# A change to a kernel

A Trainium2 kernel in raw Bass. Each change is traced through the code before it is run; then its result is given, and at the end why.

## The inputs

From the reference program:

~~~python
kernel_name = 'mk_flamingo_gated_d1_seqx_r8_4f330a'
~~~

The reference program's inputs, by name, type and shape:

~~~text
x: float32 [4, 256, 256]
ctx_1024: float32 [4, 64, 128]
mask_BxS2_bf1: bool [4, 64]
g_xattn: float32 [1]
g_ffn: float32 [1]
L0_xattn_Wq: float32 [256, 2048]
L0_xattn_Wk: float32 [128, 1024]
L0_xattn_Wv: float32 [128, 1024]
L0_xattn_Wo: float32 [2048, 256]
L0_ffn_gate_w: float32 [4, 256]
L0_ffn_w1: float32 [4, 512, 256]
L0_ffn_w3: float32 [4, 512, 256]
L0_ffn_w2: float32 [4, 256, 512]
L0_ffn_sw1: float32 [256, 256]
L0_ffn_sw3: float32 [256, 256]
L0_ffn_sw2: float32 [256, 256]
~~~

## The kernel

This version passes the check below. Parts that the changes do not touch are left out, as marked.

~~~python
import math
from contextlib import ExitStack
import concourse.bass as bass
from concourse import mybir
F32 = mybir.dt.float32
F32R = mybir.dt.float32r
BF16 = mybir.dt.bfloat16
I32 = mybir.dt.int32
U32 = mybir.dt.uint32
U8 = mybir.dt.uint8
ALU = mybir.AluOpType
ACT = mybir.ActivationFunctionType
AX = mybir.AxisListType
P = 128
NB, T, D = 4, 256, 256
S, DV = 64, 128
NH, NG, HD = 16, 8, 128
KD = D // P
NT = NB * T // P
TPB = T // P
NE, H, HS = 4, 512, 256
JE, JS = H // P, HS // P
# ... lines 23 to 25 left out
UPC = 2 * KD * P
FFC = UPC + D
REG = 2 * SW * KD
NBLK = 2 * NT + NE - 1
# ... lines 30 to 35 left out
HALVES = [(0, 4), (4, 8)]
GROUPS = [(0, 4), (4, 8)]
FIRST = (2 * 4 * P - NE * (P - 1) + P - 1) // P
def wait(eng, sem, n):
    if isinstance(n, int) and n <= 0:
        return
    eng.wait_ge(sem, n)
def build(nc, x, ctxT_kv0, mask, gates, kvq, wo, gwT, ffn, ident_c, before_c, out):
    with ExitStack() as ctx:
        def sb(name, shape, dt=F32):
            return ctx.enter_context(nc.sbuf_tensor(name, shape, dt))
        def sem(name):
            return ctx.enter_context(nc.semaphore(name))
        reg = sb("reg", [P, 2 * NB * REG], F32R)
        reg_at = nc.sbuf_base - 2 * NB * REG * 4
        def over(name, at, shape, dt):
            return nc.alloc_sbuf_tensor_at(name, shape, dt, offset=reg_at + at * 4)
        x_sb = sb("x_sb", [P, NT * D])
        xT_hi = sb("xT_hi", [P, KD, NT * P], F32R)
        xT_lo = sb("xT_lo", [P, KD, NT * P], F32R)
        PT_hi = sb("PT_hi", [P, NG, P], F32R)
        PT_lo = sb("PT_lo", [P, NG, P], F32R)
        w_hi = sb("w_hi", [P, JS, FFC], F32R)
        w_lo = sb("w_lo", [P, JS, FFC], F32R)
# ... lines 60 to 62 left out
        xn2 = sb("xn2", [P, 2, D])
        ident = sb("ident", [P, P])
        before = sb("before", [P, NE * NE])
# ... lines 66 to 72 left out
        tg = sb("tg", [P, 2])
        gw_sb = sb("gw_sb", [P, KD * NE])
        gw = sb("gw", [P, KD, 2 * NE], F32R)
# ... lines 76 to 91 left out
        logits = sb("logits", [P, NT, NE])
        lmax = sb("lmax", [P, NT])
        lsub = sb("lsub", [P, NT, NE])
# ... lines 95 to 97 left out
        gt = sb("gt", [P, NT, NE * NE])
        eq = sb("eq", [P, NT, NE * NE])
        rank = sb("rank", [P, NT, NE])
# ... lines 101 to 133 left out
        tok = sb("tok", [P, NBLK], U32)
        A_all = reg[:, 0:NB * REG].rearrange("p (b n) -> p b n", b=NB)
        VO_all = reg[:, NB * REG:].rearrange("p (b n) -> p b n", b=NB)
        A_hi = A_all[:, :, 0:2 * SW].rearrange("p b (k n) -> p k b n", k=KD)
        A_lo = A_all[:, :, 2 * SW:].rearrange("p b (k n) -> p k b n", k=KD)
        VO_hi = VO_all[:, :, 0:2 * SW].rearrange("p b (g n) -> p b g n", g=NG)
        VO_lo = VO_all[:, :, 2 * SW:].rearrange("p b (g n) -> p b g n", g=NG)
        WE = JE * FFC
        e_all = reg[:, 0:NE * 2 * WE].rearrange("p (e n) -> p e n", e=NE)
# ... lines 143 to 152 stand in the diff
        selw = sb("selw", [P, NT * NE, 3, NJ], BF16)
# ... lines 154 to 159 stand in the diff
        raw_wo = probs[:, 0, :].rearrange("p (s n) -> p s n", s=2)
        VT = probs[:, 1, 0:2 * NB * S].rearrange("p (s n) -> p s n", s=2)
        ctx_kv0 = probs[:, 1, 2 * NB * S:2 * NB * S + NB * S + 2 * HD]
# ... lines 163 to 165 left out
        mask_f = xn0[:, 0, :]
        first_tile = probs[:, 0, :].rearrange("p (a n) -> p a n", a=2)
        x2d = nc.dram_tensor("x2d", (NT * P, D), F32, kind="Internal").ap()
# ... lines 169 to 178 stand in the diff
        count_ps = [b[:, 64:64 + NE] for b in route_ps]
        tab_ps = bankR[:, 1, 128:128 + NE * 5 * NJ].rearrange("p (e v j) -> p e v j", e=NE, v=5)
        hid_ps = bankR[:, 0, :]
        ctx_ld, x_ld, const_ld = sem("ctx_ld"), sem("x_ld"), sem("const_ld")
        kvq_ld = [sem(f"kvq_ld{i}") for i in range(2)]
        wo_ld = [sem(f"wo_ld{i}") for i in range(2)]
        ffn_ld = [sem(f"ffn_ld{i}") for i in range(RS)]
        prep = sem("prep")
        onerow_ok, tg_ok, made_ok = sem("onerow_ok"), sem("tg_ok"), sem("made_ok")
        gwhi_ok, gwlo_ok = sem("gwhi_ok"), sem("gwlo_ok")
        kv_ps, k_hi, kv_sb = sem("kv_ps"), sem("k_hi"), sem("kv_sb")
        wq_hi, wq_lo = sem("wq_hi"), sem("wq_lo")
        a_ps, a_hi, a_lo = sem("a_ps"), sem("a_hi"), sem("a_lo")
        vo_ps, vo_hi, vo_lo = sem("vo_ps"), sem("vo_hi"), sem("vo_lo")
        st1, mv_ok, bias_ok, vare_ok, rstd_ok = sem("st1"), sem("mv_ok"), sem("bias_ok"), sem("vare_ok"), sem("rstd_ok")
        mrneg_ok, mhalf_ok = sem("mrneg_ok"), sem("mhalf_ok")
        xn_ok, xt_ps, xt_hi, xt_lo = sem("xn_ok"), sem("xt_ps"), sem("xt_hi"), sem("xt_lo")
        sc_half, mx_half, sub_half, exp_half = sem("sc_half"), sem("mx_half"), sem("sub_half"), sem("exp_half")
        sc_ps, mx_ok, sub_ok, exp_ok = sem("sc_ps"), sem("mx_ok"), sem("sub_ok"), sem("exp_ok")
        den_ok, rcp_ok, p_ok = sem("den_ok"), sem("rcp_ok"), sem("p_ok")
        pt_ps, pt_hi, pt_lo = sem("pt_ps"), sem("pt_hi"), sem("pt_lo")
        pv_ps, x1_ok, st2, mv2_ok = sem("pv_ps"), sem("x1_ok"), sem("st2"), sem("mv2_ok")
        vare2_ok, rstd2_ok, mrneg2_ok, xn2_ok = sem("vare2_ok"), sem("rstd2_ok"), sem("mrneg2_ok"), sem("xn2_ok")
        x2_ps, x2_hi, x2_lo = sem("x2_ps"), sem("x2_hi"), sem("x2_lo")
# ... lines 203 to 214 stand in the diff
        u_ps, h_silu, h_gate, h_ps, h_hi, h_lo, y_ps, y_ok, y_add = [sem(n) for n in (
            "u_ps", "h_silu", "h_gate", "h_ps", "h_hi", "h_lo", "y_ps", "y_ok", "y_add")]
        def split3(eng, acc, l_hi, l_lo, r_hi, r_lo, start, stop, **kw):
            eng.matmul(acc, l_hi, r_hi, start=start, stop=False, **kw)
            eng.matmul(acc, l_hi, r_lo, start=False, stop=False, **kw)
            return eng.matmul(acc, l_lo, r_hi, start=False, stop=stop, **kw)
        def by_head(ap):
            return ap.rearrange("p (h s) -> p h s", s=S)
        def xtile(n):
            return x_sb[:, bass.ds(n * D, D)]
        def cols(n):
            return slice(n * P, (n + 1) * P)
# ... lines 227 to 284 left out
        def _(pe):
# ... lines 286 to 295 left out
            def query_side(g, s):
                pe.wait_ge(kv_sb, g + 1)
                pe.wait_ge(wq_lo, g + 1)
                for hh in range(2):
                    wait(pe, a_lo, (g - 1) * 2 + hh + 1)
                    for k in range(KD):
                        c = hh * D + k * P
                        mm = split3(pe, bankQ[:, hh, k * D:(k + 1) * D], w_hi[:, s, c:c + P], w_lo[:, s, c:c + P],
                                    KT_hi[:, s, :], KT_lo[:, s, :], True, True)
                    mm.then_inc(a_ps, 1)
            def output_side(g, s, n):
                pe.wait_ge(wo_ld[s], (n + 1) * 16)
                for pair in range(2):
                    wait(pe, vo_lo, (g - 1) * 2 + pair + 1)
                    for r in range(2):
                        b = pair * 2 + r
                        for hh in range(2):
                            mm = pe.matmul(bankR[hh * S:(hh + 1) * S, pair, r * D:(r + 1) * D], VT[:, s, b * S:(b + 1) * S],
# ... lines 314 to 323 left out
            def turn_x(b):
                pe.wait_ge(xn_ok, (b + 1) * TPB)
                wait(pe, xt_lo, b)
                for par in range(TPB):
                    for k in range(KD):
                        c = (par * KD + k) * P
                        mm = pe.transpose(turn_ps[:, c:c + P], xn0[:, par, k * P:(k + 1) * P], ident[:, :])
                mm.then_inc(xt_ps, 1)
            def scores_half(n, hf):
# ... lines 333 to 336 left out
                for k in range(KD):
                    mm = split3(pe, acc, xT_hi[:, k, cols(n)], xT_lo[:, k, cols(n)],
# ... lines 339 to 346 left out
            def turn_p(n, q):
                if q == 0:
                    pe.wait_ge(p_ok, n + 1)
                for g in range(NG // 2):
                    c = (q * NG // 2 + g) * P
                    mm = pe.transpose(bankR[:, q, g * P:(g + 1) * P], probs[:, n % 2, c:c + P], ident[:, :])
                mm.then_inc(pt_ps, 1)
            def attend(n, q):
# ... lines 355 to 359 left out
                for g in range(q * NG // 2, (q + 1) * NG // 2):
                    mm = split3(pe, pv_acc[n], PT_hi[:, g, :], PT_lo[:, g, :], VO_hi[:, n // TPB, g, :], VO_lo[:, n // TPB, g, :],
                                g == 0, g == NG - 1)
                if q == 1:
                    mm.then_inc(pv_ps, 1)
            def attend_and_turn(n):
                for q in range(2):
                    attend(n, q)
                    if n + 1 < NT:
                        turn_p(n + 1, q)
                    if q == 0 and n >= 2:
# ... lines 371 to 408 stand in the diff
                pe.wait_ge(keep_ok, h + 1)
                if h == 0:
                    pe.wait_ge(made_ok, 2)
# ... lines 412 to 414 left out
                pe.matmul(place_ps[h][:, t0:t1, :], earlier[:, :], keep16[:, t0:t1, :], start=True, stop=False, skip_group_check=True)
                for t in range(t1 - 1):
                    a = max(t + 1, t0)
                    pe.matmul(place_ps[h][:, a:t1, :], ones16[:, :], keep16[:, t, :].unsqueeze(1).to_broadcast([P, t1 - a, NE]),
                              start=False, stop=t == t1 - 2, skip_group_check=True)
                for t in range(t1):
                    mm = pe.matmul(count_ps[h], ones16[:, :], keep16[:, t, :], start=False, stop=t == t1 - 1, skip_group_check=True)
                mm.then_inc(place_done, 1)
            def token_table(h):
                pe.wait_ge(sel_ok, h + 1)
                if h == 0:
                    pe.wait_ge(pt_lo, 2 * NT)
                else:
                    pe.wait_ge(wgt_ok, 1)
                for t in range(GROUPS[h][1]):
                    for e in range(NE):
                        mm = pe.matmul(tab_ps[:, e, 0:2, :], spot[:, t * NE + e, :], sel[:, t * NE + e, :, :],
                                       start=t + e == 0, stop=t == GROUPS[h][1] - 1, skip_group_check=True)
                mm.then_inc(tok_ps, 1)
            def weight_table(h):
# ... lines 435 to 439 left out
                for t in range(GROUPS[h][1]):
                    for e in range(NE):
                        mm = pe.matmul(tab_ps[:, e, 2:5, :], spot[:, t * NE + e, :], selw[:, t * NE + e, :, :],
                                       start=t + e == 0, stop=t == GROUPS[h][1] - 1, skip_group_check=True)
                mm.then_inc(wgt_ps, 1)
            def turn_block(i):
                pe.wait_ge(gx_ld[i % 4], 16 * (i // 4 + 1))
                if i == 0:
                    pe.wait_ge(lg_rd, NT)
                wait(pe, g_lo, i)
                for k in range(KD):
                    mm = pe.transpose(turn_ps[:, k * P:(k + 1) * P], x_blk[:, i % 4, k * P:(k + 1) * P], ident[:, :])
                mm.then_inc(g_ps, 1)
            def expert_of(i):
                if i in (0, FIRST):
                    pe.wait_ge(list_ok, 1 if i == 0 else 2)
                return pe.value_load(exp_of[0:1, i:i + 1], min_val=0, max_val=NE - 1)
            def up_block(i, e, between):
# ... lines 458 to 464 stand in the diff
                    for k in range(KD):
                        o = (mat * KD + k) * P
                        mm = split3(pe, up_ps[i % 2][:, mat, :], gT_hi[:, i % 2, k * P:(k + 1) * P], gT_lo[:, i % 2, k * P:(k + 1) * P],
                                    hi[:, :, o:o + P], lo[:, :, o:o + P], k == 0, k == KD - 1)
                        if mat + k == 0:
                            between()
                    mm.then_inc(u_ps, 1)
            def turn_hidden(i):
                pe.wait_ge(h_gate, i + 1)
                wait(pe, h_lo, i)
                for j in range(JE):
                    mm = pe.transpose(hid_ps[:, j * P:(j + 1) * P], hid_f[:, i % 2, j * P:(j + 1) * P], ident[:, :])
                mm.then_inc(h_ps, 1)
            def down_block(i, e):
# ... lines 479 to 482 left out
                for j in range(JE):
                    o = slice(j * P, (j + 1) * P)
                    mm = split3(pe, y_acc, hT_hi[:, i % 2, o], hT_lo[:, i % 2, o], hi[:, j, UPC:FFC], lo[:, j, UPC:FFC],
# ... lines 486 to 520 left out
            turn_x2(0)
            pe.wait_ge(gwlo_ok, 1)
            for n in range(2, 5):
                scores(n + 3)
                attend_and_turn(n)
                turn_x2(n - 1)
            attend_and_turn(5)
            attend(6, 0)
            turn_x2(4)
# ... lines 530 to 583 stand in the diff
                if i + 1 < NBLK:
# ... lines 585 to 590 stand in the diff
                    weight_table(1)
            turn_hidden(NBLK - 1)
            down_block(NBLK - 1, e[NBLK - 1])
        @block.scalar
        def _(act):
            def split_wq(g, s, n):
                act.wait_ge(kvq_ld[s], (n + 1) * 16)
                wait(act, a_ps, (g - 1) * 2)
                act.copy(w_hi[:, s, 0:2 * D], raw_kvq[:, s, 2 * HD:KVQ]).then_inc(wq_hi, 1)
# ... lines 600 to 622 left out
            def normal_x(b):
                wait(act, xt_ps, b)
                for n in range(b * TPB, (b + 1) * TPB):
                    act.activation(xn0[:, n % TPB, :], xtile(n), ACT.Identity, bias=mrneg[:, n:n + 1],
                                   scale=rstd[:, n:n + 1]).then_inc(xn_ok, 1)
# ... lines 628 to 631 left out
            def exponent(n):
                act.wait_ge(sub_ok, n + 1)
                act.activation(probs[:, n % 2, :], probs[:, n % 2, :], ACT.Exp, scale=SCALE).then_inc(exp_ok, 1)
            def split_p(n, q):
                act.wait_ge(pt_ps, n * 2 + q + 1)
                act.copy(PT_hi[:, q * NG // 2:(q + 1) * NG // 2, :],
                         bankR[:, q, :].rearrange("p (g n) -> p g n", n=P)).then_inc(pt_hi, 1)
            def normal_x2(n):
                act.wait_ge(mrneg2_ok, n + 1)
                if n >= 2:
                    act.wait_ge(x2_ps, n - 1)
                    act.wait_ge(x2_st[n % 2], 16 * (n // 2))
# ... lines 644 to 650 stand in the diff
                if m < JS:
                    act.wait_ge(a_ps, 2 * NG)
                    to = w_hi[:, m, :]
                else:
                    e, j = divmod(m - JS, JE)
                    act.wait_ge(*((sc_ps, 2 * TPB + e * TPB) if e < NE - 1 else (pv_ps, 2 * TPB)))
                    if e == NE - 2:
# ... lines 658 to 685 stand in the diff
                if i in (0, FIRST):
                    act.wait_ge(list_ok, 1 if i == 0 else 2)
                    act.wait_ge(tokt_ok, 1 if i == 0 else 2)
                c = act.value_load(col[0:1, i:i + 1], min_val=0, max_val=(NE * NJ if i < FIRST else NCOL) - 1)
                act.copy(tok[:, i:i + 1], tok_tab[:, bass.ds(c, 1)]).then_inc(tok_ok, 1)
                return c
            def out_block(i, c):
                act.wait_ge(y_ps, i + 1)
                if i in (0, FIRST):
                    act.wait_ge(wgt_ok, 1 if i == 0 else 2)
                wait(act, y_add, 16 * (i - 3))
                act.activation(y_blk[:, i % 4, :], y_acc, ACT.Copy,
                               scale=(wgt_first if i < FIRST else wgt_tab)[:, bass.ds(c, 1)]).then_inc(y_ok, 1)
# ... lines 699 to 741 left out
            for n in range(2, 5):
# ... lines 743 to 746 left out
                normal_x2(n - 1)
                split_w(2 * n + 3)
                split_p(n + 1, 0)
            split_p(5, 1)
            split_x2(3)
            exponent(7)
            split_p(6, 0)
            normal_x2(4)
            split_p(6, 1)
            split_w(12)
            split_p(7, 0)
# ... lines 758 to 796 stand in the diff
                if i > 0:
# ... lines 798 to 805 stand in the diff
                if i == 2:
                    c.append(tokens_of(FIRST + 1))
            split_hidden(NBLK - 1)
            out_block(NBLK - 1, c[NBLK - 1])
        @block.vector
        def _(dve):
            def split_kv(g, s):
                dve.wait_ge(k_hi, g + 1)
                dve.tensor_tensor(KT_lo[:, s, :], bankP[:, s, 0:NB * S], KT_hi[:, s, :].bitcast(F32), ALU.subtract)
                wait(dve, vo_ps, (g - 1) * 2)
                dve.tensor_copy(VT[:, s, :], bankP[:, s, NB * S:]).then_inc(kv_sb, 1)
# ... lines 817 to 868 left out
            def finish_x(h):
                t0, t1 = HALVES[h]
# ... lines 871 to 877 left out
            def split_p(n, q):
                dve.wait_ge(pt_hi, n * 2 + q + 1)
                o = slice(q * NG // 2, (q + 1) * NG // 2)
                dve.tensor_tensor(PT_lo[:, o, :], bankR[:, q, :].rearrange("p (g n) -> p g n", n=P),
                                  PT_hi[:, o, :].bitcast(F32), ALU.subtract).then_inc(pt_lo, 1)
            def add_attention(n):
                dve.wait_ge(pv_ps, n + 1)
                b = n // TPB
                dve.scalar_tensor_tensor(xtile(n), pv_acc[n], tga[:, b:b + 1], xtile(n), ALU.mult, ALU.add).then_inc(x1_ok, 1)
            def statistics(n):
                dve.wait_ge(x1_ok, n + 1)
                dve.bn_stats(stats2[:, n * 6:n * 6 + 6], xtile(n)).then_inc(st2, 1)
            def aggregate(n):
                dve.wait_ge(st2, n + 1)
# ... lines 892 to 944 stand in the diff
                dve.wait_ge(route, k + 1)
                dve.tensor_scalar(slot[:, a:z], place[:, a:z], P - 1, None, ALU.bitwise_and).then_inc(route, 1)
# ... lines 947 to 953 stand in the diff
                a, z = GROUPS[h][0] * NE, GROUPS[h][1] * NE
# ... lines 955 to 968 stand in the diff
                dve.reciprocal(lrcp[:, t0:t1], lsum[:, t0:t1]).then_inc(wpart, 1)
                dve.wait_ge(wpart, k + 2)
                dve.tensor_tensor(lexp[:, t0:t1, :], lexp[:, t0:t1, :], lrcp[:, t0:t1].unsqueeze(2).to_broadcast([P, t1 - t0, NE]),
                                  ALU.mult).then_inc(wpart, 1)
                dve.wait_ge(wpart, k + 3)
                dve.tensor_tensor(comb[:, a:z].rearrange("p (t e) -> p t e", e=NE), lexp[:, t0:t1, :], keep[:, t0:t1, :],
                                  ALU.mult).then_inc(wpart, 1)
                dve.wait_ge(wpart, k + 4)
                dve.tensor_copy(val[:, a:z, 2], comb[:, a:z]).then_inc(wpart, 1)
                dve.wait_ge(wpart, k + 5)
                dve.tensor_tensor(cres[:, a:z], comb[:, a:z], val[:, a:z, 2], ALU.subtract).then_inc(comb_ok, 1)
                dve.wait_ge(comb_ok, h * 3 + 1)
                dve.tensor_copy(val[:, a:z, 3], cres[:, a:z]).then_inc(comb_ok, 1)
                dve.wait_ge(comb_ok, h * 3 + 2)
                dve.tensor_tensor(val[:, a:z, 4], cres[:, a:z], val[:, a:z, 3], ALU.subtract).then_inc(comb_ok, 1)
                dve.wait_ge(comb_ok, h * 3 + 3)
                dve.tensor_tensor(selw[:, a:z, :, :], hit[:, a:z, :].unsqueeze(2).to_broadcast([P, n, 3, NJ]),
                                  val[:, a:z, 2:5].unsqueeze(3).to_broadcast([P, n, 3, NJ]), ALU.mult).then_inc(selw_ok, 1)
            def list_first():
                dve.wait_ge(settled, 1)
                dve.tensor_scalar(nblk[:, :], count_i[:, :], 7, None, ALU.logical_shift_right).then_inc(lists, 1)
                dve.wait_ge(lists, 1)
                dve.tensor_tensor_scan(blk_end[:, 1:], ones4[:, :], nblk[:, :], 0.0, ALU.mult, ALU.add).then_inc(lists, 1)
                dve.wait_ge(lists, 2)
                dve.tensor_scalar(full_end[:, 1:], blk_end[:, 1:], float(FIRST), None, ALU.min).then_inc(lists, 1)
                dve.wait_ge(lists, 3)
                dve.tensor_tensor(taken[:, 0:NE], full_end[:, 1:], full_end[:, 0:NE], ALU.subtract).then_inc(lists, 1)
                dve.tensor_tensor(past[:, 0:FIRST, :], iota_i[:, 0:FIRST].unsqueeze(2).to_broadcast([P, FIRST, NE]),
                                  full_end[:, 1:].unsqueeze(1).to_broadcast([P, FIRST, NE]), ALU.is_ge).then_inc(lists, 1)
                dve.wait_ge(lists, 4)
                dve.tensor_scalar(skip[:, :], taken[:, 0:NE], -1.0, float(NJ), ALU.mult, ALU.add).then_inc(lists, 1)
                dve.tensor_tensor(ahead[:, :], taken[:, 1:], taken[:, 0:NE], ALU.subtract).then_inc(lists, 1)
                list_end(0, FIRST, 0.0, 7)
# ... lines 1002 to 1025 left out
            def read_tokens(h):
                dve.wait_ge(tok_ps, h + 1)
                with nc.allow_low_precision("small whole numbers"):
                    dve.tensor_reduce(tok_tab[:, 0:NE * NJ].rearrange("p (e j) -> p e j", e=NE),
                                      tab_ps[:, :, 0:2, :].rearrange("p e v j -> p e j v"), AX.X, ALU.add).then_inc(tokt_ok, 1)
                dve.wait_ge(tokt_ok, h + 1)
# ... lines 1032 to 1114 left out
            for n in range(2, 6):
# ... lines 1116 to 1120 left out
                aggregate(n - 1)
# ... lines 1122 to 1125 left out
                read_logits(n - 2)
                split_p(n + 1, 0)
            add_attention(5)
            split_p(6, 1)
            statistics(5)
            aggregate(5)
# ... lines 1132 to 1192 stand in the diff
                    read_weights(1)
            split_hidden(NBLK - 1)
        @block.gpsimd
        def _(pool):
            def split_wq(g, s):
                pool.wait_ge(wq_hi, g + 1)
                pool.tensor_tensor(w_lo[:, s, 0:2 * D], raw_kvq[:, s, 2 * HD:KVQ], w_hi[:, s, 0:2 * D].bitcast(F32),
                                   ALU.subtract).then_inc(wq_lo, 1)
            def finish_x(h):
                t0, t1 = HALVES[h]
# ... lines 1203 to 1210 left out
            def scale_x2(n):
# ... lines 1212 to 1216 left out
                pool.tensor_scalar(mrneg2[:, n:n + 1], mv2[:, n * 2:n * 2 + 1], -1.0, rstd2[:, n:n + 1], ALU.mult, ALU.mult).then_inc(mrneg2_ok, 1)
            def split_w(m):
                pool.wait_ge(wf_hi, m + 1)
                if m < JS:
                    lo, hi = w_lo[:, m, :], w_hi[:, m, :]
                else:
                    e, j = divmod(m - JS, JE)
                    lo, hi = (w[:, e, j * FFC:(j + 1) * FFC] for w in (e_lo, e_hi))
                pool.tensor_tensor(lo, raw[:, (m + 2) % RS, :], hi.bitcast(F32), ALU.subtract).then_inc(wf_lo, 1)
            def raise_e(h):
                t0, t1 = GROUPS[h]
# ... lines 1228 to 1236 stand in the diff
                        pool.wait_ge(x2_st[s], 32 if i == 0 else 64)
                pool.wait_ge(tok_ok, i + 1)
                wait(pool, g_ps, i - 3)
                pool.indirect_dma_start(out=x_blk[:, i % 4, :], out_offset=None, in_=x2d[:, :],
                                        in_offset=bass.IndirectOffsetOnAxis(ap=tok[:, i:i + 1], axis=0),
                                        bounds_check=NT * P - 1).then_inc(gx_ld[i % 4], 16)
            def scatter(i):
# ... lines 1244 to 1246 left out
                wait(pool, y_add, 16 * i)
# ... lines 1248 to 1279 left out
            for n in range(2, 5):
                split_w(2 * n + 1)
                scale_x2(n - 1)
                split_w(2 * n + 2)
                normal_p(n + 2)
            split_w(11)
            scale_x2(4)
            normal_p(7)
            split_w(12)
            scale_x2(5)
            split_w(13)
            scale_x2(6)
            split_w(14)
            scale_x2(7)
# ... lines 1294 to 1306 stand in the diff
                    gather(i + FIRST)
def kernel(x, ctx_1024, mask_BxS2_bf1, g_xattn, g_ffn, L0_xattn_Wq, L0_xattn_Wk, L0_xattn_Wv, L0_xattn_Wo,
           L0_ffn_gate_w, L0_ffn_w1, L0_ffn_w3, L0_ffn_w2, L0_ffn_sw1, L0_ffn_sw3, L0_ffn_sw2):
# ... lines 1310 to 1316 left out
    wqT = a(L0_xattn_Wq).reshape(D, NG, 2, HD).transpose(1, 3, 2, 0).reshape(NG, HD, 2 * D)
# ... lines 1318 to 1339 left out
    for name, v in arrays.items():
        v = np.ascontiguousarray(v)
        feed[f"{name}_dram"] = v
        args.append(nc.dram_tensor(f"{name}_dram", v.shape, _mybir.dt.from_np(v.dtype), kind="ExternalInput").ap())
# ... lines 1344 to 1347 left out
~~~

## The check

Each version is built for the chip and then run in the instruction-level simulator with its race detector on. The run must end, and the outputs must be finite and agree with the reference within bounds. A version can fail by a data race, a semaphore race, a deadlock, NaN or inf, wrong values, a read of memory that it has not written, or a refusal by the build. The simulator fills memory that was never written with NaN and refuses most reads of bytes that still belong to an earlier tile. The race detector takes semaphore waits and drains, with what follows from them, as order. Queue order serves between TensorE's matmuls and transposes, except in the row-tile case below; on another engine it does not order a compute instruction's write after an earlier compute instruction's read, whatever the distance. It also counts as data races, when nothing orders them, two engines on one PSUM bank and 32-partition quadrant, reads included; two matmuls from different row tiles of one tiling mode into one bank and quadrant; and two Pool instructions in which different Q7 cores both read or both write the same 16 partitions, the cores being counted from each operand's start partition. A wait on an engine's compute instruction covers its earlier compute instructions. Most reads of SBUF or PSUM bytes last written under another tensor's name are refused, padding included.

## Change 1, to the kernel above

~~~diff
--- before.py
+++ after.py
@@ -143,10 +143,7 @@
         e_hi, e_lo = e_all[:, :, 0:WE], e_all[:, :, WE:]
         SP2, SP3 = (NB + 2) * REG, (NB + 3) * REG
         spot = over("spot", SP2, [P, NT * NE, P], BF16)
-        s_hid = over("s_hid", SP2 + 2048, [P, 2, HS], F32)
-        s_y = over("s_y", SP2 + 2560, [P, 2, D], F32)
-        sT_hi = over("sT_hi", SP2 + 3072, [P, 2, HS], F32R)
-        sT_lo = over("sT_lo", SP2 + 3584, [P, 2, HS], F32R)
+        sT = [over("sT_first", SP3, [P, 2, JS, 4 * P], F32R), over("sT_rest", SP2 + 2048, [P, 2, JS, 4 * P], F32R)]
         hT = over("hT", SP3, [P, 2, 2, H], F32R)
         hT_hi, hT_lo = hT[:, :, 0, :], hT[:, :, 1, :]
         sel = nc.alloc_sbuf_tensor_at("sel", [P, NT * NE, 2, NJ], BF16, offset=bias_at)
@@ -154,6 +151,7 @@
         gT_hi = over("gT_hi", SP3 + 2048, [P, 2, KD * P], F32R)
         gT_lo = over("gT_lo", SP3 + 2560, [P, 2, KD * P], F32R)
         hid_f = over("hid_f", SP3 + 3072, [P, 2, H], F32)
+        s_hid = hid_f
         x_blk = probs[:, 0, :].rearrange("p (s n) -> p s n", s=4)
         y_blk = probs[:, 1, :].rearrange("p (s n) -> p s n", s=4)
         raw_kvq = raw
@@ -169,10 +167,11 @@
         bankP, bankQ, bankR, bankS = [ctx.enter_context(nc.psum_tensor(f"bank{c}", [P, 2, 512], F32)) for c in "PQRS"]
         scores_ps = [bankP, bankQ]
         up_ps = [bankP, bankQ]
-        su_ps = [bankP[:, 0, :], bankP[:, 1, :]]
-        sh_ps, sd_ps = bankQ[:, 0, 0:HS], bankQ[:, 1, 0:D]
+        su_ps = [(bankP[:, 0, :], bankP[:, 1, :]), (bankQ[:, 0, :], bankR[:, 0, :])]
         turn_ps = bankS[:, 0, :]
         y_acc = bankS[:, 1, 0:D]
+        sd_ps = [bankQ[:, 1, 0:D], y_acc]
+        x2t_ps = [bankS[:, int(n == NT - 2), 0:D] for n in range(NT)]
         pv_acc = [{NT - 3: bankP[:, 0, 0:D], NT - 2: bankP[:, 1, 0:D]}.get(n, y_acc) for n in range(NT)]
         route_ps = [bankQ[:, 1, :], bankR[:, 1, :]]
         place_ps = [b[:, 0:NT * NE].rearrange("p (t e) -> p t e", e=NE) for b in route_ps]
@@ -203,12 +202,12 @@
         x2_st = [sem(f"x2_st{i}") for i in range(2)]
         wf_hi, wf_lo = sem("wf_hi"), sem("wf_lo")
         lg_ps, lg_rd = sem("lg_ps"), sem("lg_rd")
+        largest = sem("largest")
         lsub_ok, lexp_ok, keep_ok, place_done = sem("lsub_ok"), sem("lexp_ok"), sem("keep_ok"), sem("place_done")
         lists, route, spot_ok, sel_ok, comb_ok, wpart = sem("lists"), sem("route"), sem("spot_ok"), sem("sel_ok"), sem("comb_ok"), sem("wpart")
         selw_ok, tok_ps, wgt_ps, settled, list_ok = sem("selw_ok"), sem("tok_ps"), sem("wgt_ps"), sem("settled"), sem("list_ok")
         tokt_ok, wgt_ok, tok_ok = sem("tokt_ok"), sem("wgt_ok"), sem("tok_ok")
-        s_up, s_silu, s_gate, s_ps, s_hi, s_lo, s_dn, s_out = [sem(n) for n in (
-            "s_up", "s_silu", "s_gate", "s_ps", "s_hi", "s_lo", "s_dn", "s_out")]
+        s_up, s_silu, s_gate, s_hi, s_lo, s_dn = [sem(n) for n in ("s_up", "s_silu", "s_gate", "s_hi", "s_lo", "s_dn")]
         xf_ok, base_st = sem("xf_ok"), sem("base_st")
         gx_ld = [sem(f"gx_ld{i}") for i in range(4)]
         g_ps, g_hi, g_lo = sem("g_ps"), sem("g_hi"), sem("g_lo")
@@ -371,38 +370,39 @@
                         gate_logits(n - 2)
             def turn_x2(n):
                 pe.wait_ge(xn2_ok, n + 1)
-                wait(pe, lg_rd, n)
+                if n == NT - 2:
+                    pe.wait_ge(x1_ok, NT)
+                else:
+                    wait(pe, lg_rd, min(n, NT - 2))
                 for k in range(KD):
-                    mm = pe.transpose(turn_ps[:, k * P:(k + 1) * P], xn2[:, n % 2, k * P:(k + 1) * P], ident[:, :])
+                    mm = pe.transpose(x2t_ps[n][:, k * P:(k + 1) * P], xn2[:, n % 2, k * P:(k + 1) * P], ident[:, :])
                 mm.then_inc(x2_ps, 1)
             def gate_logits(n):
                 pe.wait_ge(x2_lo, n + 1)
                 for k in range(KD):
                     for i, half in enumerate((xT_hi, xT_lo)):
-                        mm = pe.matmul(turn_ps[:, 0:2 * NE], half[:, k, cols(n)], gw[:, k, :], start=k + i == 0, stop=k + i == KD)
+                        mm = pe.matmul(x2t_ps[n][:, 0:2 * NE], half[:, k, cols(n)], gw[:, k, :], start=k + i == 0, stop=k + i == KD)
                 mm.then_inc(lg_ps, 1)
-            def shared_up(n):
-                pe.wait_ge(x2_lo, n + 1)
-                wait(pe, s_gate, n - 1)
-                mats = "p s (m k n) -> p k m s n"
+            def shared_up(u, mat):
+                hf, j = divmod(u, JS)
+                t = slice(hf * 4 * P, (hf + 1) * 4 * P)
+                pe.wait_ge(x2_lo, 4 * hf + 4)
+                wait(pe, s_gate, u - 1)
                 for k in range(KD):
-                    mm = split3(pe, su_ps[n % 2], xT_hi[:, k, cols(n)], xT_lo[:, k, cols(n)],
-                                w_hi[:, :, 0:UPC].rearrange(mats, m=2, k=KD)[:, k], w_lo[:, :, 0:UPC].rearrange(mats, m=2, k=KD)[:, k],
-                                k == 0, k == KD - 1)
+                    c = slice((mat * KD + k) * P, (mat * KD + k + 1) * P)
+                    mm = split3(pe, su_ps[j][mat], w_hi[:, j, c], w_lo[:, j, c], xT_hi[:, k, t], xT_lo[:, k, t], k == 0, k == KD - 1)
                 mm.then_inc(s_up, 1)
-            def shared_turn(n):
-                pe.wait_ge(s_gate, n + 1)
-                wait(pe, s_lo, n)
+            def shared_down(n):
+                hf = n // 4
+                pe.wait_ge(s_lo, JS * (hf + 1))
+                wait(pe, xf_ok, n - 1)
+                if n == 0:
+                    pe.wait_ge(settled, 1)
+                if n == 1:
+                    pe.wait_ge(lg_rd, NT - 1)
                 for j in range(JS):
-                    mm = pe.transpose(sh_ps[:, j * P:(j + 1) * P], s_hid[:, n % 2, j * P:(j + 1) * P], ident[:, :])
-                mm.then_inc(s_ps, 1)
-            def shared_down(n):
-                pe.wait_ge(s_lo, n + 1)
-                wait(pe, s_out, n)
-                for j in range(JS):
-                    o = slice(j * P, (j + 1) * P)
-                    mm = split3(pe, sd_ps, sT_hi[:, n % 2, o], sT_lo[:, n % 2, o], w_hi[:, j, UPC:FFC], w_lo[:, j, UPC:FFC],
-                                j == 0, j == JS - 1)
+                    mm = split3(pe, sd_ps[n % 2], sT[hf][:, 0, j, cols(n % 4)], sT[hf][:, 1, j, cols(n % 4)],
+                                w_hi[:, j, UPC:FFC], w_lo[:, j, UPC:FFC], j == 0, j == JS - 1)
                 mm.then_inc(s_dn, 1)
             def places(h):
                 t0, t1 = GROUPS[h]
@@ -458,7 +458,7 @@
                 pe.wait_ge(g_lo, i + 1)
                 wait(pe, h_gate, i - 1)
                 if i == 0:
-                    pe.wait_ge(s_gate, NT)
+                    pe.wait_ge(s_gate, 2 * JS)
                 hi = e_hi[:, bass.ds(e, 1), :].rearrange("p a (j c) -> p (a j) c", c=FFC)
                 lo = e_lo[:, bass.ds(e, 1), :].rearrange("p a (j c) -> p (a j) c", c=FFC)
                 for mat in range(2):
@@ -530,54 +530,43 @@
             turn_p(7, 0)
             attend(6, 1)
             turn_p(7, 1)
+            gate_logits(4)
             attend(7, 0)
-            gate_logits(4)
+            turn_x2(5)
             attend(7, 1)
-            turn_x2(5)
             pe.wait_ge(wf_lo, JS)
-            pe.wait_ge(x1_ok, NT - 2)
-            shared_up(0)
+            pe.wait_ge(x1_ok, NT - 1)
+            shared_up(0, 0)
             places(0)
+            shared_up(0, 1)
             gate_logits(5)
-            pe.wait_ge(x1_ok, NT - 1)
-            shared_up(1)
             turn_x2(6)
-            shared_turn(0)
-            shared_up(2)
+            pe.wait_ge(pt_lo, 2 * NT)
+            shared_up(1, 0)
+            turn_x2(7)
+            shared_up(1, 1)
             gate_logits(6)
-            shared_turn(1)
-            pe.wait_ge(settled, 1)
-            shared_down(0)
-            shared_up(3)
-            turn_x2(7)
-            shared_turn(2)
-            shared_down(1)
+            shared_up(2, 0)
+            shared_up(2, 1)
             gate_logits(7)
             token_table(0)
-            shared_up(4)
-            shared_turn(3)
+            shared_down(0)
+            shared_down(1)
+            shared_up(3, 0)
+            shared_up(3, 1)
             shared_down(2)
-            shared_up(5)
-            shared_turn(4)
             shared_down(3)
-            shared_up(6)
-            shared_turn(5)
+            e = [expert_of(0)]
             shared_down(4)
-            shared_up(7)
-            shared_turn(6)
             shared_down(5)
-            e = [expert_of(0)]
+            shared_down(6)
             turn_block(0)
-            shared_turn(7)
-            shared_down(6)
             pe.wait_ge(wf_lo, NM)
             for i in range(NBLK):
                 if i + 1 < NBLK:
                     turn_block(i + 1)
                 if i == 1:
-                    pe.wait_ge(s_out, NT)
-                if i == 2:
-                    token_table(1)
+                    pe.wait_ge(xf_ok, NT)
                 up_block(i, e[i], lambda: turn_hidden(i - 1) if i > 0 else shared_down(7))
                 if i == 0:
                     places(1)
@@ -585,6 +574,8 @@
                     e.append(expert_of(i + 1))
                 if i == 1:
                     weight_table(0)
+                if i == 2:
+                    token_table(1)
                 if i > 0:
                     down_block(i - 1, e[i - 1])
                 if i == 5:
@@ -644,7 +635,7 @@
                 act.activation(xn2[:, n % 2, :], xtile(n), ACT.Identity, bias=mrneg2[:, n:n + 1], scale=rstd2[:, n:n + 1]).then_inc(xn2_ok, 1)
             def split_x2(n):
                 act.wait_ge(x2_ps, n + 1)
-                act.copy(xT_hi[:, :, cols(n)], turn_ps[:, 0:D].rearrange("p (k n) -> p k n", k=KD)).then_inc(x2_hi, 1)
+                act.copy(xT_hi[:, :, cols(n)], x2t_ps[n].rearrange("p (k n) -> p k n", k=KD)).then_inc(x2_hi, 1)
             def split_w(m):
                 s = (m + 2) % RS
                 act.wait_ge(ffn_ld[s], (m // RS + 1) * 16)
@@ -658,28 +649,29 @@
                         act.wait_ge(pv_ps, TPB)
                     to = e_hi[:, e, j * FFC:(j + 1) * FFC]
                 act.copy(to, raw[:, s, :]).then_inc(wf_hi, 1)
-            def shared_silu(n):
-                act.wait_ge(s_up, n + 1)
-                wait(act, s_ps, n - 1)
-                act.activation(s_hid[:, n % 2, :], su_ps[n % 2][:, 0:HS], ACT.Silu).then_inc(s_silu, 1)
-            def shared_split(n):
-                act.wait_ge(s_ps, n + 1)
-                wait(act, s_dn, n - 1)
-                act.copy(sT_hi[:, n % 2, :], sh_ps).then_inc(s_hi, 1)
-            def shared_out(n):
-                act.wait_ge(s_dn, n + 1)
-                wait(act, xf_ok, n - 1)
-                act.activation(s_y[:, n % 2, :], sd_ps, ACT.Copy, scale=tg[:, 1:2]).then_inc(s_out, 1)
+            def shared_silu(u):
+                act.wait_ge(s_up, 2 * u + 1)
+                if u == 0:
+                    act.wait_ge(pv_ps, NT)
+                wait(act, s_lo, u - 1)
+                act.activation(s_hid[:, u % 2, :], su_ps[u % JS][0], ACT.Silu).then_inc(s_silu, 1)
+            def shared_split(u):
+                act.wait_ge(s_gate, u + 1)
+                act.copy(sT[u // JS][:, 0, u % JS, :], s_hid[:, u % 2, :]).then_inc(s_hi, 1)
             def split_block(i):
                 act.wait_ge(g_ps, i + 1)
                 wait(act, u_ps, 2 * (i - 1))
                 act.copy(gT_hi[:, i % 2, :], turn_ps[:, 0:D]).then_inc(g_hi, 1)
             def silu_block(i):
                 act.wait_ge(u_ps, 2 * i + 1)
+                if i == 0:
+                    act.wait_ge(s_lo, 2 * JS)
                 wait(act, h_ps, i - 1)
                 act.activation(hid_f[:, i % 2, :], up_ps[i % 2][:, 0, :], ACT.Silu).then_inc(h_silu, 1)
             def split_hidden(i):
                 act.wait_ge(h_ps, i + 1)
+                if i == 0:
+                    act.wait_ge(s_dn, NT)
                 wait(act, y_ps, i - 1)
                 act.copy(hT_hi[:, i % 2, :], hid_ps).then_inc(h_hi, 1)
             def tokens_of(i):
@@ -758,39 +750,34 @@
             split_x2(4)
             split_w(13)
             split_p(7, 1)
+            normal_x2(5)
+            split_w(14)
+            split_x2(5)
             act.wait_ge(lsub_ok, 1)
             t1 = GROUPS[0][1]
             act.activation(lexp[:, 0:t1, :], lsub[:, 0:t1, :], ACT.Exp).then_inc(lexp_ok, 1)
             act.activation(warm[:, :], mhalf[:, 0:1], ACT.Silu)
-            normal_x2(5)
-            split_w(14)
-            split_x2(5)
+            normal_x2(6)
             shared_silu(0)
             split_w(15)
-            normal_x2(6)
-            shared_silu(1)
+            split_w(16)
+            normal_x2(7)
             split_x2(6)
             shared_split(0)
-            normal_x2(7)
+            split_x2(7)
+            shared_silu(1)
+            split_w(17)
+            shared_split(1)
             shared_silu(2)
-            shared_split(1)
-            split_w(16)
-            shared_out(0)
+            shared_split(2)
+            c = [tokens_of(0)]
             shared_silu(3)
-            split_x2(7)
-            shared_split(2)
-            split_w(17)
-            c = []
-            for n in range(4, NT):
-                shared_out(n - 3)
-                shared_silu(n)
-                shared_split(n - 1)
-                for i in range(max(2 * n - 9, 0), min(2 * n - 7, FIRST)):
-                    c.append(tokens_of(i))
-            shared_out(NT - 3)
+            c.append(tokens_of(1))
+            shared_split(3)
+            for i in range(2, FIRST - 1):
+                c.append(tokens_of(i))
             split_block(0)
-            shared_split(NT - 1)
-            shared_out(NT - 2)
+            c.append(tokens_of(FIRST - 1))
             for i in range(NBLK):
                 if i + 1 < NBLK:
                     split_block(i + 1)
@@ -798,8 +785,6 @@
                     split_hidden(i - 1)
                 if i > 1 and i + FIRST - 1 - (i == 2) < NBLK:
                     c.append(tokens_of(i + FIRST - 1 - (i == 2)))
-                if i == 0:
-                    shared_out(NT - 1)
                 silu_block(i)
                 if i > 0:
                     out_block(i - 1, c[i - 1])
@@ -892,53 +877,62 @@
                 dve.bn_aggr(mv2[:, n * 2:n * 2 + 2], stats2[:, n * 6:n * 6 + 6]).then_inc(mv2_ok, 1)
             def split_x2(n):
                 dve.wait_ge(x2_hi, n + 1)
-                dve.tensor_tensor(xT_lo[:, :, cols(n)], turn_ps[:, 0:D].rearrange("p (k n) -> p k n", k=KD),
+                dve.tensor_tensor(xT_lo[:, :, cols(n)], x2t_ps[n].rearrange("p (k n) -> p k n", k=KD),
                                   xT_hi[:, :, cols(n)].bitcast(F32), ALU.subtract).then_inc(x2_lo, 1)
             def read_logits(n):
                 dve.wait_ge(lg_ps, n + 1)
-                dve.tensor_reduce(logits[:, n, :], turn_ps[:, 0:2 * NE].rearrange("p (i e) -> p e i", i=2), AX.X, ALU.add).then_inc(lg_rd, 1)
-            def shared_gate(n):
-                dve.wait_ge(s_silu, n + 1)
-                dve.tensor_tensor(s_hid[:, n % 2, :], su_ps[n % 2][:, HS:2 * HS], s_hid[:, n % 2, :], ALU.mult).then_inc(s_gate, 1)
-            def shared_split(n):
-                dve.wait_ge(s_hi, n + 1)
-                dve.tensor_tensor(sT_lo[:, n % 2, :], sh_ps, sT_hi[:, n % 2, :].bitcast(F32), ALU.subtract).then_inc(s_lo, 1)
+                dve.tensor_reduce(logits[:, n, :], x2t_ps[n][:, 0:2 * NE].rearrange("p (i e) -> p e i", i=2), AX.X, ALU.add).then_inc(lg_rd, 1)
+            def shared_gate(u):
+                dve.wait_ge(s_silu, u + 1)
+                dve.wait_ge(s_up, 2 * u + 2)
+                dve.tensor_tensor(s_hid[:, u % 2, :], su_ps[u % JS][1], s_hid[:, u % 2, :], ALU.mult).then_inc(s_gate, 1)
+            def shared_split(u):
+                dve.wait_ge(s_hi, u + 1)
+                dve.tensor_tensor(sT[u // JS][:, 1, u % JS, :], s_hid[:, u % 2, :],
+                                  sT[u // JS][:, 0, u % JS, :].bitcast(F32), ALU.subtract).then_inc(s_lo, 1)
+            def add_shared(n):
+                dve.wait_ge(s_dn, n + 1)
+                dve.scalar_tensor_tensor(xtile(n), sd_ps[n % 2], tg[:, 1:2], xtile(n), ALU.mult, ALU.add).then_inc(xf_ok, 1)
+            def below_largest(h):
+                t0, t1 = GROUPS[h]
+                lg = logits[:, t0:t1, :]
+                dve.wait_ge(lg_rd, t1)
+                dve.tensor_reduce(lmax[:, t0:t1], lg, AX.X, ALU.max).then_inc(largest, 1)
+                dve.wait_ge(largest, h + 1)
+                dve.tensor_tensor(lsub[:, t0:t1, :], lg, lmax[:, t0:t1].unsqueeze(2).to_broadcast([P, t1 - t0, NE]),
+                                  ALU.subtract).then_inc(lsub_ok, 1)
             def choose(h):
                 t0, t1 = GROUPS[h]
-                k, nt = h * 10, t1 - t0
+                k, nt = h * 9, t1 - t0
                 lg = logits[:, t0:t1, :]
                 def pairs(ap):
                     return ap[:, t0:t1, :].rearrange("p t (e j) -> p t e j", e=NE)
                 dve.wait_ge(lg_rd, t1)
                 dve.wait_ge(made_ok, 2)
-                dve.tensor_reduce(lmax[:, t0:t1], lg, AX.X, ALU.max).then_inc(route, 1)
                 dve.tensor_tensor(pairs(gt), lg.unsqueeze(2).to_broadcast([P, nt, NE, NE]),
                                   lg.unsqueeze(3).to_broadcast([P, nt, NE, NE]), ALU.is_gt).then_inc(route, 1)
                 dve.tensor_tensor(pairs(eq), lg.unsqueeze(2).to_broadcast([P, nt, NE, NE]),
                                   lg.unsqueeze(3).to_broadcast([P, nt, NE, NE]), ALU.is_equal).then_inc(route, 1)
-                dve.wait_ge(route, k + 1)
-                dve.tensor_tensor(lsub[:, t0:t1, :], lg, lmax[:, t0:t1].unsqueeze(2).to_broadcast([P, nt, NE]),
-                                  ALU.subtract).then_inc(lsub_ok, 1)
-                dve.wait_ge(route, k + 3)
+                dve.wait_ge(route, k + 2)
                 dve.tensor_tensor(eq[:, t0:t1, :], eq[:, t0:t1, :], before[:, :].unsqueeze(1).to_broadcast([P, nt, NE * NE]),
                                   ALU.mult).then_inc(route, 1)
+                dve.wait_ge(route, k + 3)
+                dve.tensor_tensor(gt[:, t0:t1, :], gt[:, t0:t1, :], eq[:, t0:t1, :], ALU.add).then_inc(route, 1)
                 dve.wait_ge(route, k + 4)
-                dve.tensor_tensor(gt[:, t0:t1, :], gt[:, t0:t1, :], eq[:, t0:t1, :], ALU.add).then_inc(route, 1)
+                dve.tensor_reduce(rank[:, t0:t1, :], pairs(gt), AX.X, ALU.add).then_inc(route, 1)
                 dve.wait_ge(route, k + 5)
-                dve.tensor_reduce(rank[:, t0:t1, :], pairs(gt), AX.X, ALU.add).then_inc(route, 1)
-                dve.wait_ge(route, k + 6)
                 dve.tensor_scalar(keep16[:, t0:t1, :], rank[:, t0:t1, :], 2.0, None, ALU.is_lt).then_inc(keep_ok, 1)
                 dve.tensor_scalar(rest[:, t0:t1, :], rank[:, t0:t1, :], 2.0, None, ALU.is_ge).then_inc(wpart, 1)
                 dve.tensor_scalar(keep[:, t0:t1, :], rank[:, t0:t1, :], 2.0, tg[:, 1:2], ALU.is_lt, ALU.mult).then_inc(wpart, 1)
-                dve.wait_ge(wpart, h * 8 + 1)
+                dve.wait_ge(wpart, h * 3 + 1)
                 dve.tensor_tensor(rest[:, t0:t1, :], rest[:, t0:t1, :], from_end[:, t0:t1].unsqueeze(2).to_broadcast([P, nt, NE]),
                                   ALU.mult).then_inc(wpart, 1)
             def settle(h):
                 t0, t1 = GROUPS[h]
                 a, z = t0 * NE, t1 * NE
-                k = h * 10 + 6
+                k = h * 9 + 5
                 dve.wait_ge(place_done, h + 1)
-                dve.wait_ge(wpart, h * 8 + 3)
+                dve.wait_ge(wpart, h * 3 + 3)
                 dve.tensor_tensor(place[:, a:z].rearrange("p (t e) -> p t e", e=NE), place_ps[h][:, t0:t1, :], rest[:, t0:t1, :],
                                   ALU.add).then_inc(route, 1)
                 dve.tensor_scalar(count_i[:, :], count_ps[h], float(h * (P - 1)), None, ALU.add).then_inc(settled, 1)
@@ -947,7 +941,7 @@
                 dve.tensor_scalar(blk[:, a:z], place[:, a:z], 7, None, ALU.logical_shift_right).then_inc(route, 1)
             def spots(h, t0, t1):
                 a, z = t0 * NE, t1 * NE
-                dve.wait_ge(route, h * 10 + 9)
+                dve.wait_ge(route, h * 9 + 8)
                 dve.tensor_tensor(spot[:, a:z, :], iota_j[:, :].unsqueeze(1).to_broadcast([P, z - a, P]),
                                   slot[:, a:z].unsqueeze(2).to_broadcast([P, z - a, P]), ALU.is_equal).then_inc(spot_ok, 1)
             def select(h):
@@ -955,14 +949,14 @@
                 n = z - a
                 dve.tensor_tensor(hit[:, a:z, :], iota_j[:, 0:NJ].unsqueeze(1).to_broadcast([P, n, NJ]),
                                   blk[:, a:z].unsqueeze(2).to_broadcast([P, n, NJ]), ALU.is_equal).then_inc(route, 1)
-                dve.wait_ge(route, h * 10 + 10)
+                dve.wait_ge(route, h * 9 + 9)
                 dve.wait_ge(spot_ok, 2 * h + 2)
                 dve.tensor_tensor(sel[:, a:z, :, :], hit[:, a:z, :].unsqueeze(2).to_broadcast([P, n, 2, NJ]),
                                   val[:, a:z, 0:2].unsqueeze(3).to_broadcast([P, n, 2, NJ]), ALU.mult).then_inc(sel_ok, 1)
             def weigh(h):
                 t0, t1 = GROUPS[h]
                 a, z = t0 * NE, t1 * NE
-                n, k = z - a, h * 8 + 3
+                n, k = z - a, h * 5 + 6
                 dve.wait_ge(lexp_ok, h + 1)
                 dve.tensor_reduce(lsum[:, t0:t1], lexp[:, t0:t1, :], AX.X, ALU.add).then_inc(wpart, 1)
                 dve.wait_ge(wpart, k + 1)
@@ -1132,61 +1126,61 @@
             split_p(7, 0)
             split_x2(4)
             add_attention(6)
+            statistics(6)
             split_p(7, 1)
+            aggregate(6)
+            read_logits(4)
+            below_largest(0)
             choose(0)
-            read_logits(4)
-            statistics(6)
-            aggregate(6)
-            settle(0)
             split_x2(5)
             add_attention(7)
             statistics(7)
             aggregate(7)
-            shared_gate(0)
+            settle(0)
             spots(0, 0, 2)
             read_logits(5)
+            shared_gate(0)
+            split_x2(6)
+            spots(0, 2, 4)
+            split_x2(7)
+            shared_split(0)
             shared_gate(1)
-            split_x2(6)
-            shared_split(0)
-            spots(0, 2, 4)
             read_logits(6)
+            select(0)
+            shared_split(1)
+            list_first()
             shared_gate(2)
-            shared_split(1)
-            select(0)
-            shared_gate(3)
-            split_x2(7)
-            shared_split(2)
-            list_first()
             read_logits(7)
             read_tokens(0)
-            shared_gate(4)
+            add_shared(0)
+            shared_split(2)
+            add_shared(1)
+            below_largest(1)
+            shared_gate(3)
+            add_shared(2)
             shared_split(3)
-            shared_gate(5)
-            shared_split(4)
-            weigh(0)
-            shared_gate(6)
-            shared_split(5)
-            shared_gate(7)
-            shared_split(6)
+            for n in range(3, 7):
+                add_shared(n)
             split_block(0)
-            shared_split(7)
+            add_shared(7)
             choose(1)
             for i in range(NBLK):
                 if i + 1 < NBLK:
                     split_block(i + 1)
-                if i == 2:
-                    read_tokens(1)
                 if i > 0:
                     split_hidden(i - 1)
                 gate_block(i)
                 if i == 0:
                     settle(1)
+                    weigh(0)
                     spots(1, 4, 6)
-                    spots(1, 6, 8)
                 if i == 1:
                     read_weights(0)
+                    spots(1, 6, 8)
                     select(1)
                     list_rest()
+                if i == 2:
+                    read_tokens(1)
                 if i == 4:
                     weigh(1)
                 if i == 5:
@@ -1228,9 +1222,6 @@
                 pool.wait_ge(lsub_ok, h + 1)
                 pool.tensor_tensor(lexp[:, t0:t1, :], euler[:, t0 * NE:t1 * NE].rearrange("p (t e) -> p t e", e=NE),
                                    lsub[:, t0:t1, :], ALU.pow).then_inc(lexp_ok, 1)
-            def add_shared(n):
-                pool.wait_ge(s_out, n + 1)
-                pool.tensor_tensor(xtile(n), xtile(n), s_y[:, n % 2, :], ALU.add).then_inc(xf_ok, 1)
             def gather(i):
                 if i in (0, FIRST):
                     for s in range(2):
@@ -1294,13 +1285,10 @@
             split_w(15)
             split_w(16)
             split_w(17)
-            add_shared(0)
-            for n in range(1, 6):
-                add_shared(n)
-                gather(n - 1)
-            add_shared(6)
-            add_shared(7)
+            for i in range(FIRST - 1):
+                gather(i)
             raise_e(1)
+            gather(FIRST - 1)
             for i in range(NBLK):
                 scatter(i)
                 if i + FIRST < NBLK:
~~~

### Trace

1. Hunks in diff order.
- Overlays: `s_hid`, `s_y`, `sT_hi`, `sT_lo` go; `sT_first` at SP3 and `sT_rest` at SP2 + 2048 arrive, and `s_hid = hid_f`.
- PSUM: `su_ps` becomes P0/P1 and Q0/R0; `sd_ps` becomes Q1/S1; `x2t_ps` is S0, except S1 for n = 6.
- Semaphores: `largest` is new; `s_ps` and `s_out` go.
- PE: shared up is transposed (hidden on partitions, 512 tokens); `shared_turn` goes; `token_table(1)` moves after `up_block(2)`.
- ACT: `shared_silu`/`shared_split` run per unit, `shared_out` goes, and waits are added in `silu_block(0)` and `split_hidden(0)`.
- DVE: `add_shared` arrives, `below_largest` is split off, `route`/`wpart` are renumbered, `weigh(0)` moves to i == 0, and `read_tokens(1)` moves after `gate_block(2)`.
- Pool: `add_shared` goes and the gathers are regrouped.

2. Overlays. `sT` is 2·2·512 = 2048 words. `sT_first` covers SP3 to SP3 + 2048, exactly `hT`'s range; `gT` and `hid_f` begin at SP3 + 2048 and SP3 + 3072. `spot` is 32·128 bf16 = 2048 words from SP2, so `sT_rest` begins where it ends. Can ACT write `hT_hi` while PE still reads `sT_first`? `split_hidden(0)` has `act.wait_ge(s_dn, NT)`. Can `silu_block(0)` overwrite `s_hid` early? It waits `s_lo, 2 * JS` = 4, the last shared split. Is VO still being read when unit 0 writes SP3? `act.wait_ge(pv_ps, NT)` closes that.

3. Shared up. The lhsT is `w_hi[:, j, c]`, with c = (mat·2 + k)·128, giving [128 d, 128 hidden]. The rhs is `xT_hi[:, k, t]`, [128 d, 512], and the output is one 2 KiB bank. This is the layout that the removed `"p s (m k n) -> p k m s n"` view described. `shared_down` uses the [hidden, tokens] result as lhsT, so no transpose is needed. Unit u reuses `su_ps[u % 2]` after `s_gate >= u - 1`, which is unit u − 2's gate. For u = 0, P0 and P1 held `pv_acc` 5 and 6; `x1_ok >= 7` covers both. For u = 1, R0 held the P transposes; `pt_lo >= 16` covers DVE's reads, and ACT's behind them through `pt_hi`.

4. Banks Q1 and S. Does `shared_down(0)` overwrite the routing results in Q1? It waits `settled` 1, the DVE instruction after the `place` read. Does `turn_x2(6)` overwrite `pv_acc[7]` in S1? It waits `x1_ok, NT`. `turn_x2(7)` waits `lg_rd` 6, S0's last reader being n = 5. `shared_down(1)` waits `lg_rd` 7, after n = 6's logits are read. `shared_down(n)` waits `xf_ok >= n - 1`, which frees the slot used by n − 2. `turn_block(0)` waits `lg_rd, NT`. All are ordered.

5. Counters. `route` per group: gt and eq 2, product 3, sum 4, rank 5, place 6, slot and blk 8, hit 9. The offsets h·9, + 5, + 8 and + 9 agree. `wpart`: `choose(0)` reaches 3, `choose(1)` reaches 6, and `weigh(0)` runs 7 to 11 with k = 6; `weigh(1)` has k = 11. `settle(1)` waits 6. These agree.

6. Preamble liveness. ACT `tokens_of(0)` stands before `shared_silu(3)` and needs `list_ok` 1 and `tokt_ok` 1; DVE does `list_first()` and `read_tokens(0)` before `shared_gate(3)`. DVE `add_shared(0)` needs `shared_down(0)`, which needs `s_lo` 2, met by `shared_split(1)` earlier on DVE. `shared_down(4)` needs `s_lo` 4 and `xf_ok` 3; `add_shared(2)` and `shared_split(3)` precede what waits on it. `add_shared(7)` needs `shared_down(7)` inside `up_block(0)`, whose `g_lo` 1 comes from `split_block(0)` just before. No cycle appears here.

7. Block loop, i = 0 and 1. `places(1)` needs `keep_ok` 2, given by `choose(1)` before the loop. At i = 1, PE runs `up_block(1)` then `weight_table(0)`; DVE runs `gate_block(1)`, `read_weights(0)`, `spots`, `select(1)`, `list_rest`. ACT runs `silu_block(1)` before `out_block(0)`, which needs `wgt_ok` 1. So `gate_block(1)` is not held by `wgt_ok`, and this trip advances.

8. Block loop, i = 2. FIRST = (1024 − 508 + 127) // 128 = 5. On ACT the order is `split_block(3)`, `split_hidden(1)`, then
`c.append(tokens_of(i + FIRST - 1 - (i == 2)))`, which is `tokens_of(5)`, and only then `silu_block(2)`. As 5 is FIRST, `tokens_of(5)` executes `act.wait_ge(list_ok, 2)` and `act.wait_ge(tokt_ok, 2)`. `list_ok` 2 belongs to `list_rest()`, reached at DVE's i = 1. Who raises `tokt_ok` to 2?

9. The printed increment of `tokt_ok` is in `read_tokens(h)`, whose own `dve.wait_ge(tokt_ok, h + 1)` fits one increment per call. Could `read_tokens(0)` give two? Then that wait would already be met on entry to h = 1 and would not order the reduction with what follows, so one per call is the reading that holds. The second is `read_tokens(1)`. In the changed DVE loop at i = 2 the order is `split_block(3)`, `split_hidden(1)`, `gate_block(2)`, then `if i == 2: read_tokens(1)`.

10. Can `gate_block(2)` finish without `silu_block(2)`? Its body is left out. `silu_block(i)` writes SiLU into `hid_f[:, i % 2, :]`, and `turn_hidden` reads `hid_f` after `h_gate >= i + 1`, so the gate must multiply the SiLU result in place, after `h_silu` reaches 3. Only `silu_block(2)` can supply that third `h_silu`. Hence ACT waits at `tokens_of(5)` for DVE's `read_tokens(1)`; DVE waits in `gate_block(2)` for ACT's `silu_block(2)`, which stands behind `tokens_of(5)`. The Trainium skill's PSUM page says ScalarE and VectorE queues are strict FIFO, so neither can pass its wait.

11. Does PE break the cycle? `up_block(2)` needs `g_lo` 3 and `h_gate` 1, and its inner `turn_hidden(1)` needs `h_gate` 2; all arrive. `token_table(1)` then raises `tok_ps` to 2, but its reader is stuck behind the gate. The removed placement had `read_tokens(1)` before `gate_block(2)` and `token_table(1)` before `up_block(2)`, so ACT's wait was met without SiLU 2. The cycle comes from the DVE move.

12. Forecast: the overlays, banks and counters close on printed waits, while at i = 2 ACT and DVE wait on each other on every schedule. No earlier fault was found, so the run should stop in a deadlock. What remains open is the unseen body of `gate_block`.

Verdict before the run: it deadlocks (chance of passing: 4 in 100).

### Result

The version deadlocked.

~~~text
DeadlockException: Deadlock detected!
simulate(): machine quiescent with 5 timeline(s) still parked — deadlock:
  Core 0: DVE waits for ACT, ACT waits for DVE.
  The program has branches, so an instruction said to be still to come may never run.
  Core 0: DVE is stuck at I-5449 (EventSemaphore, just before kernel.py:1036): h_silu (Sem205) is 2 and must be >= 3. ACT I-4380 (Activation, kernel.py:670) would add 1, but comes 6 instructions after I-4365, where ACT is stuck; 16 more instructions would add to it.
  Core 0: ACT is stuck at I-4365 (TensorLoad, kernel.py:681): tokt_ok (Sem186) is 1 and must be >= 2. DVE I-5452 (TensorReduce, kernel.py:1023) would add 1, but comes 2 instructions after I-5449, where DVE is stuck.
  Core 0: PE is stuck at I-1546 (EventSemaphore, just before kernel.py:476): h_gate (Sem206) is 2 and must be >= 3. DVE I-5450 (TensorTensor, kernel.py:1036) would add 1, but comes 1 instruction after I-5449, where DVE is stuck; 16 more instructions would add to it.
  Core 0: SP is stuck at I-5923 (UnconditionalBranch, just after kernel.py:280): y_add (Sem212) is 16 and must be >= 304. PL I-5772 (DMACopy, kernel.py:1239) would add 16, but comes 5 instructions after I-5764, where PL is stuck; 17 more instructions would add to it.
  Core 0: PL is stuck at I-5764 (EventSemaphore, just before kernel.py:1231): tok_ok (Sem188) is 5 and must be >= 6. ACT I-4373 (TensorCopy, kernel.py:682) would add 1, but comes 4 instructions after I-4365, where ACT is stuck; 13 more instructions would add to it.
~~~

## Trying a fix

Steps 8 to 10 found it: ACT's parked `tokt_ok` 1 of 2 is `tokens_of(5)`, and DVE's parked `h_silu` 2 of 3 is `gate_block(2)`, ahead of `read_tokens(1)`. PE's `h_gate`, PL's `tok_ok` and SP's `y_add` waits follow. `read_tokens(1)` must precede that gate.

~~~diff
--- before.py
+++ after.py
@@ -1170,4 +1170,6 @@
                 if i > 0:
                     split_hidden(i - 1)
+                if i == 2:
+                    read_tokens(1)
                 gate_block(i)
                 if i == 0:
@@ -1180,6 +1182,4 @@
                     select(1)
                     list_rest()
-                if i == 2:
-                    read_tokens(1)
                 if i == 4:
                     weigh(1)
~~~

`token_table(1)` may stay after `up_block(2)`: that block needs `g_lo` 3, `h_gate` 2 and `h_lo` 1, all raised without `gate_block(2)`. Then `tok_ps` 2 releases `read_tokens(1)`, `tokens_of(5)` and `silu_block(2)` in turn. `split_hidden(1)` needs only `turn_hidden(1)`, inside `up_block(2)`. No count or space changes. The remaining risk is a race or a later deadlock among the new shared-expert orders, hidden until now; none shows in the printed waits. Chance of passing: 80 in 100.

The patched version passed the check.

The run confirms that restoring `read_tokens(1)` before `gate_block(2)` cures the deadlock; the patched version was not run on a chip. It takes back the DVE move past the gate, though `read_tokens(1)` now follows `split_hidden(1)` where it once preceded it, and it keeps `token_table(1)` after `up_block(2)`. It gives up letting `gate_block(2)` run before the second table is read. By the printed lines, ACT's `tokens_of(FIRST)` could instead follow `silu_block(2)`, so the "must" above holds only for ACT's order as it stands.

## Why change 1 failed

The deciding rule is in-order execution on ScalarE and VectorE: the Trainium skill's PSUM page calls both queues strict FIFO. Before the change, `read_tokens(1)` ahead of `gate_block(2)` protected the same ACT order.

The Trainium skill's page on debugging hangs lists an unsatisfiable set of waits as a cause, so a chip would hang too; that was not run.

The trace in hindsight. Steps 8 to 10 decided it and hold. Step 10 inferred the unprinted body of `gate_block`, and step 9 inferred one `tokt_ok` increment per call; the message agrees with both.

Step 11's account of PE fits its park past `up_block(2)`, and its last sentence, that the cycle comes from the DVE move, is borne out: the patch only puts `read_tokens(1)` back ahead of `gate_block(2)`, and the version passes. The trace named no second fault, and the passing run showed none.

To carry over. When a call that raises a semaphore is moved later in one engine's loop trip, list what it now stands behind, and check whether any of it needs, directly or through another engine, something that the waiting engine does only after its wait.
